# A change to a kernel

A Trainium2 kernel in raw Bass. Each change is traced through the code before it is run; then its result is given, and at the end why.

## The inputs

From the reference program:

~~~python
kernel_name = 'mk_decoder_postln_d1_seqx_r8_0944d7'
~~~

The reference program's inputs, by name, type and shape:

~~~text
x: float32 [4, 256, 256]
ctx_1024: float32 [4, 256, 128]
L0_attn_wq: float32 [256, 256]
L0_attn_bq: float32 [256]
L0_attn_wk: float32 [256, 256]
L0_attn_bk: float32 [256]
L0_attn_wv: float32 [256, 256]
L0_attn_bv: float32 [256]
L0_attn_wg: float32 [256, 256]
L0_attn_bg: float32 [256]
L0_attn_wo: float32 [256, 256]
L0_attn_bo: float32 [256]
L0_attn_gn_w: float32 [256]
L0_attn_gn_b: float32 [256]
L0_attn_gamma: float32 [16]
L0_xattn_in_proj_w: float32 [256, 128]
L0_xattn_conv_w: float32 [256, 4]
L0_xattn_conv_b: float32 [256]
L0_xattn_x_proj_w: float32 [40, 256]
L0_xattn_dt_proj_w: float32 [256, 8]
L0_xattn_dt_proj_b: float32 [256]
L0_xattn_A_log: float32 [256, 16]
L0_xattn_D: float32 [256]
L0_ffn_Wg: float32 [8, 256]
L0_ffn_W1: float32 [896, 256]
L0_ffn_W2: float32 [256, 896]
L0_ffn_W3: float32 [896, 256]
L0_ffn_A1: float32 [8, 32, 256]
L0_ffn_B1: float32 [8, 896, 32]
L0_ffn_A2: float32 [8, 32, 896]
L0_ffn_B2: float32 [8, 256, 32]
L0_ffn_A3: float32 [8, 32, 256]
L0_ffn_B3: float32 [8, 896, 32]
~~~

## The kernel

This version passes the check below. Parts that the changes do not touch are left out, as marked.

~~~python
import concourse.bass as bass
from concourse import mybir
from contextlib import ExitStack
B, S, H = 4, 256, 256
P = 128
NT, NH2 = S // P, H // P
HEADS, DH = 16, 16
GH = P // DH
DI, DS, DR, DC = 256, 16, 8, 4
E, R, F = 8, 32, 896
FM = F // P
EPS = 1e-5
NR = 2 * E + 4
UN = 2
UNITS = 2 * DS // UN
CONSTS = 20 + E
VEC = {}
_at = 0
for _n, _w in (("bq", 2), ("bk", 2), ("bg", 2), ("gnw", 2), ("gnb", 2), ("cw", 2 * DC), ("cb", 2),
               ("dtb", 2), ("D", 2), ("alog", 2 * DS)):
    VEC[_n] = (_at, _at + _w)
    _at += _w
NVEC = _at
FFW = {}
_at = 0
for _n, _w in (("A1", 2 * 256), ("A3", 2 * 256), ("A2", FM * 256), ("W2", FM * H), ("B2", 2 * H)):
    FFW[_n] = (_at, _at + _w)
    _at += _w
NFFW = _at
SPLIT = ("W1", "W3", "B1", "B3")
BLOCK = F // 2
BLOCKS = len(SPLIT) * 2 * F // BLOCK
PER_W = 2 * F // BLOCK
SPLIT_ORDER = list(range(2 * PER_W)) + list(range(3 * PER_W, 4 * PER_W)) + list(range(2 * PER_W, 3 * PER_W))
FF_PIECES = [("W1",), ("W3",), ("A1", "A3"), (), ("A2",), (), ("W2",), ("B2",)]
PER = dict(
    x_in=16, xn_in=16, ctx_in=16, bc_out=16, b_in0=64, b_in1=64, c_in0=64, c_in1=64, y_out=16,
    gen_filled=21,
    conv_in=3, conv_step=6, conv_tanh=1, u_ready=1, dbl_ready=1, dt_parts=4, dt_exp=1, dt_log=1, dt_step=4,
    du_ready=1, decay_ready=2 * DS, drive_ready=UNITS, state_ready=UNITS, out_ready=UNITS, part_ready=UNITS,
    y_init=2, y_part=UNITS, yT_ready=1,
    q_ready=2, qm_ready=8, qd_ready=1, k_ready=2, gate_lin=2, gate_tanh=1, gate_ready=1, v_ready=4, kd_ready=1,
    kv_ready=1, sc_ready=8, av_done=8, gn_step=12, gn_pow=1, ro_lin=2, ro_ready=1, xb_ready=1,
    r1_ready=7, r1_pow=1, r1_shift=1, r2_shift=1, x1_ready=2, z_tanh=1, r2_ready=8, r2_pow=1, x2_ready=2, x2T_ready=2,
    lg_ready=1, lg_exp=1, rt_step=24,
    xf_filled=20, a_filled=2, rtT_ready=1, mk_ready=2, rw_ready=1, keep_ready=1, mk1_ready=1,
    xl_ready=1, am_ready=4, amh_ready=4, aml_ready=2, aml_pool=2,
    th_ready=14, s_ready=14, q3_ready=14, xs_ready=14, xsum_ready=7, xs_used=14, xsum_used=7,
    a2_ready=3, down_done=1, r3_ready=7, r3_pow=1, y_ready=2,
)
GIVEN = ("xs_used", "xsum_used", "xsum_ready", "r3_ready", "a2_ready", "xs_ready", "s_ready", "q3_ready", "y_out")
READ = dict(IN=("conv_in", 3), Q=("q_ready", 2), K=("k_ready", 2), V=("v_ready", 4), DBL=("dbl_ready", 1),
            KN=("kd_ready", 1), DT=("dt_parts", 4), GATE=("gate_lin", 2), KV=("kv_ready", 1))
FIRST = ("IN", "Q", "DBL", "DT", "K", "V", "KN", "GATE", "KV")
LATER = ("IN", "Q", "K", "V", "DBL", "KN", "DT", "GATE", "KV")
GEN_END = [("sc_ready", i + 1) for i in range(8)] + [("gn_step", 6), ("gn_step", 9), ("r1_ready", 1), ("r2_ready", 2)]
G_SC = len(LATER)
(G_MEAN, G_VAR, G_OUT, G_Y) = range(G_SC + 8, G_SC + 12)
def order(b):
    return FIRST if isinstance(b, int) else LATER
MAIN = [(0, 0), (1, 0), (0, 1), (1, 1), (2, 0), (3, 0), (2, 1), (3, 1), (4, 0), (5, 0), (4, 1), (5, 1), (6, 0), (6, 1)]
XF = [("xl_ready", 1), ("lg_ready", 1), ("rtT_ready", 1), ("mk_ready", 1), ("mk_ready", 2), ("rw_ready", 1)] + [("q3_ready", n + 1) for n in range(len(MAIN))]
X_X2, X_LG, X_RT, X_MK, X_MD, X_RW, X_MAIN = range(7)
XF_BANK = [1, 0, 2, 0, 2, 0] + [(m + 1) % 2 for m, _ in MAIN]
SPLITS = {0: 0, 1: 2, 2: 4, 3: 6, 7: 8, 9: 10, 11: 12, 12: 14}
SCANS = [[0], [1], [2], [3, 4], [5], [6], [7], [8, 9], [10], [11, 12], [13, 14], [15], [], []]
PARTS = ((0, 0), (0, 1), (1, 0))
AM_ORDER = [0, 2, 1, 3]
LAG = 2
def decoder_layer(nc, x, xT, ctxT, vec, rows, gamma, wattn, wssm, wdt, wroute, wff, wsp, out):
    f32 = mybir.dt.float32
    f32r = mybir.dt.float32r
    ALU = mybir.AluOpType
    ACT = mybir.ActivationFunctionType
    AX = mybir.AxisListType
    with ExitStack() as ctx:
        def sb(name, *shape, dtype=f32):
            return ctx.enter_context(nc.sbuf_tensor(name, list(shape), dtype))
        def ps(name, *shape):
            return ctx.enter_context(nc.psum_tensor(name, list(shape), f32))
        pow_dram = nc.dram_tensor("pow_dram", (HEADS, P, 2 * P), f32, kind="Internal").ap()
        bc_dram = nc.dram_tensor("bc_dram", (B, 2 * DS, S), f32, kind="Internal").ap()
        vec_sb = sb("vec_sb", P, NVEC)
        rows_sb = sb("rows_sb", P, 2, H)
        bv_row, bo_row = (rows_sb[:, i, :] for i in range(2))
        wattn_sb = sb("wattn_sb", P, 5, 2, H)
        wq, wk, wv, wg, wo = (wattn_sb[:, i] for i in range(5))
        wssm_sb = sb("wssm_sb", P, DI + 2 * (DR + 2 * DS))
        w_in = wssm_sb[:, 0:DI]
        w_xp = wssm_sb[:, DI:].rearrange("p (j r) -> p j r", j=2)
        wdt_sb = sb("wdt_sb", DR, DI)
        wroute_sb = sb("wroute_sb", P, 2, E)
        wff_sb = sb("wff_sb", P, NFFW)
        def ffw(name, t):
            a, b_ = FFW[name]
            return wff_sb[:, a:b_].rearrange("p (t n) -> p t n", t=t)
        A1, A3, B2 = (ffw(n, 2) for n in ("A1", "A3", "B2"))
        A2, W2 = ffw("A2", FM), ffw("W2", FM)
        def v_(name):
            a, b_ = VEC[name]
            return vec_sb[:, a:b_]
        wsplit = sb("wsplit", P, 2, len(SPLIT), 2, F, dtype=f32r)
        ident = sb("ident", P, P)
        headblk = sb("headblk", P, P)
        headavg = sb("headavg", P, P)
        bgh = sb("bgh", P, 2)
# ... lines 107 to 135 left out
        xn_sb = sb("xn_sb", P, NT, H)
        q_sb = sb("q_sb", P, 2, S)
        qm = sb("qm", P, 2, 4, P)
        qd = sb("qd", P, 2, P)
        kT = sb("kT", P, 2, S)
# ... lines 141 to 217 left out
        sem = {n: ctx.enter_context(nc.semaphore(n)) for n in PER}
        for n in ("w_vec", "w_rows", "w_gamma", "w_attn", "w_ssm", "w_dt", "w_route", "w_ff", "pow_out", "mask_in",
                  "pool_const", "dve_const", "act_const", "pow_step", "spread_const", "w_raw0", "w_raw1", "w_high", "w_low", "w_low_b3"):
            sem[n] = ctx.enter_context(nc.semaphore(n))
        block = ctx.enter_context(nc.Block())
        def need(eng, name, b, n):
            value = b * PER[name] + n
            if not (isinstance(value, int) and value == 0):
                eng.wait_ge(sem[name], value + (name in GIVEN))
        def of(ap, b):
            return ap[b] if isinstance(b, int) else ap[bass.ds(b, 1)].squeeze(0)
        def v3(ap, n):
            return ap.rearrange("p (t n) -> p t n", n=n)
        def batches(eng, stage):
            stage(0, None)
            with eng.Fori(1, B) as b:
                stage(b, b - 1)
            stage(None, B - 1)
        @block.sync
        def _(sp):
# ... lines 238 to 248 left out
            sp.wait_ge(sem["pow_step"], 9)
            sp.dma_start(pow_dram, powrow.unsqueeze(1).broadcast_to([HEADS, P, 2 * P])).then_inc(sem["pow_out"], 16)
            sp.wait_ge(sem["pow_out"], 16)
            sp.dma_start(dmask[:], bass.AP(tensor=pow_dram.tensor, offset=P - 1,
                                           ap=[[2 * P - 1, P], [2 * P * P, HEADS], [1, P]])).then_inc(sem["mask_in"], 16)
            for t in range(2):
                sp.dma_start(qdec[:, t], bass.AP(tensor=pow_dram.tensor, offset=t * GH * 2 * P * P + P,
                                                 ap=[[2 * P * P, GH], [2 * P, DH], [1, P]])).then_inc(sem["mask_in"], 16)
            sp.dma_start(wroute_sb[:], wroute).then_inc(sem["w_route"], 16)
            def spread(b):
# ... lines 259 to 278 left out
            def reload(b):
                need(sp, "gen_filled", b - 1, LATER.index("IN") + 1)
                sp.dma_start(ctx_sb[:], of(ctxT, b)).then_inc(sem["ctx_in"], 16)
                need(sp, "gen_filled", b - 1, LATER.index("GATE") + 1)
                sp.dma_start(xT_sb[:], of(xT, b)).then_inc(sem["x_in"], 16)
                need(sp, "r1_ready", b - 1, 1)
                sp.dma_start(xn_sb[:], of(x, b)).then_inc(sem["xn_in"], 16)
            def store(fb):
                need(sp, "y_ready", fb, 2)
                sp.dma_start(of(out, fb), yo[:]).then_inc(sem["y_out"], 16)
# ... lines 289 to 299 left out
        def _(pool):
# ... lines 301 to 303 left out
            pool.memset(ident[:], 0.0).then_inc(pc, 1)
            pool.memset(headblk[:], 1.0).then_inc(pc, 1)
            pool.memset(mhalf[:], -0.5).then_inc(pc, 1)
            pool.memset(decay[:], 0.0).then_inc(pc, 1)
            pool.wait_ge(pc, 5)
            pool.affine_select(out=ident[:], in_=ident[:], compare_op=ALU.not_equal, fill=1.0, base=0,
                               pattern=[[-1, P]], channel_multiplier=1).then_inc(pc, 1)
            blk = headblk[:].rearrange("p (g r) -> p g r", r=DH)
            pool.affine_select(out=blk, in_=blk, compare_op=ALU.is_ge, fill=0.0, base=0,
                               pattern=[[-DH, GH], [0, DH]], channel_multiplier=1).then_inc(pc, 1)
            pool.memset(spread_raw, 0.0).then_inc(pc, 1)
            pool.wait_ge(pc, 8)
            pool.affine_select(out=blk, in_=blk, compare_op=ALU.is_ge, fill=0.0, base=DH - 1,
                               pattern=[[DH, GH], [0, DH]], channel_multiplier=-1).then_inc(pc, 1)
            pool.memset(vpad[:], 0.0).then_inc(pc, 1)
            pool.memset(geps[:], 0.0).then_inc(pc, 1)
            for e_ in range(E):
                pool.memset(slots8[:, e_:e_ + 1], float(E - e_)).then_inc(pc, 1)
            for i in range(8):
                view = spread_raw[:, min(i, 2 + i % 2 + 2) * P:(min(i, 2 + i % 2 + 2) + 1) * P].rearrange("q (e r) -> q e r", r=R)
                step, base = (-1, -(E * (i // 2) + 4 * (i % 2))) if i < 4 else (0, -(2 * E + i - 4))
                if i == 6:
                    pool.wait_ge(pc, 17 + E)
                pool.affine_select(out=view, in_=view, compare_op=ALU.not_equal, fill=1.0, base=base,
                                   pattern=[[step, 4], [0, R]], channel_multiplier=1).then_inc(pc, 1)
            pool.wait_ge(pc, 19 + E)
            pool.tensor_scalar_mul(headavg[:], headblk[:], 1.0 / DH).then_inc(pc, 1)
            def drive_unit(b, i):
                j, c = i % 2, i // 2
                if i == 0:
                    need(pool, "du_ready", b, 1)
                if j == 0:
                    need(pool, f"b_in{c % 2}", b, 16 * (c // 2 + 1))
                need(pool, "state_ready", b, max(i - 1, 0))
                pool.tensor_tensor(drive[:, i % 2], du[:, j].unsqueeze(1).broadcast_to([P, UN, S]),
                                   brow[:, c % 2], ALU.mult).then_inc(sem["drive_ready"], 1)
            def add_part(b, i):
                j = i % 2
                if i == 0:
                    need(pool, "y_init", b, 2)
                need(pool, "part_ready", b, i + 1)
                if i >= 2:
                    need(pool, "y_part", b, i - 1)
                pool.tensor_tensor(yT[:, j], yT[:, j], part[:, i % 2], ALU.add).then_inc(sem["y_part"], 1)
            def split_low(blocks):
                for k in blocks:
                    w, c = SPLIT_ORDER[k] // PER_W, SPLIT_ORDER[k] % PER_W
                    cs = slice(c * BLOCK, (c + 1) * BLOCK)
                    pool.wait_ge(sem["w_high"], k + 1)
                    pool.tensor_tensor(wflat[:, 1, w, cs], raw[w % 2][:, cs], wflat[:, 0, w, cs], ALU.subtract
                                       ).then_inc(sem["w_low"], 1)
            def bias(b):
                need(pool, "q_ready", b, 2)
                if isinstance(b, int):
                    pool.wait_ge(sem["mask_in"], 48)
                    pool.wait_ge(sem["w_rows"], 16)
                pool.tensor_tensor(qd[:], q_sb[:, :, P:], qdec[:], ALU.mult).then_inc(sem["qd_ready"], 1)
                need(pool, "xn_in", b, 16)
                pool.tensor_tensor(xb[:], xn_sb[:], bo_row.unsqueeze(1).broadcast_to([P, NT, H]), ALU.add
                                   ).then_inc(sem["xb_ready"], 1)
            def root(b, src, dst, ready, n, done):
                need(pool, ready, b, n)
                pool.tensor_tensor(dst[:], src[:], mhalf[:], ALU.pow).then_inc(sem[done], 1)
            def stage(b, fb):
                if b is not None and not isinstance(b, int):
                    bias(b)
                if b is not None:
                    need(pool, "dt_step", b, 4)
                    pool.tensor_tensor(du[:], delta[:], u[:], ALU.mult).then_inc(sem["du_ready"], 1)
                    drive_unit(b, 0)
                    drive_unit(b, 1)
                    if isinstance(b, int):
                        bias(b)
                if fb is not None:
                    need(pool, "am_ready", fb, 4)
                    pool.tensor_tensor(mkT[:, 1], mkT[:, 0], mkT[:, 1], ALU.add).then_inc(sem["mk1_ready"], 1)
                    for i in (2, 3):
                        need(pool, "amh_ready", fb, i + 1)
                        slot = AM_ORDER[i]
                        pool.tensor_tensor(am[:, 1, slot], am_full[:, slot], am[:, 0, slot], ALU.subtract
                                           ).then_inc(sem["aml_pool"], 1)
                for n, (m, k) in enumerate(MAIN):
                    if b is not None:
                        if n == 7:
                            root(b, gvar, grs, "gn_step", 9, "gn_pow")
                        if n == 11:
                            root(b, ve, rs, "r1_ready", 7, "r1_pow")
                        for i in SCANS[n]:
                            if i + 2 < UNITS:
                                drive_unit(b, i + 2)
                            if fb is not None:
                                add_part(b, i)
                        if fb is None and n - 1 in SPLITS and SPLITS[n - 1] < 2 * PER_W:
                            split_low(range(SPLITS[n - 1], SPLITS[n - 1] + 2))
                        if n == 8:
                            need(pool, "ro_lin", b, 2)
                            need(pool, "gate_ready", b, 1)
                            pool.tensor_tensor(ro[:], rlin[:], gate[:], ALU.mult).then_inc(sem["ro_ready"], 1)
                    if fb is not None:
                        need(pool, "q3_ready", fb, n + 1)
                        if n == 0:
                            need(pool, "rw_ready", fb, 1)
                        need(pool, "xs_used", fb, max(n - 3, 0))
                        need(pool, "xsum_ready", fb, MAIN[n - 4][0] + 1 if n >= 4 else 0)
                        pool.tensor_tensor(xs[:, n % 4], fq[:, n % 2], rwT[:, k], ALU.mult).then_inc(sem["xs_ready"], 1)
                    if fb is not None:
                        if k == 1:
                            first = MAIN.index((m, 0))
                            need(pool, "xs_ready", fb, n + 1)
                            need(pool, "xsum_used", fb, max(m - 1, 0))
                            pool.tensor_tensor(xsum[:, m % 2], xs[:, first % 4], xs[:, n % 4], ALU.add
                                               ).then_inc(sem["xsum_ready"], 1)
                    if b is not None and n == 13:
                        root(b, ve, rs, "r2_ready", 8, "r2_pow")
                        if fb is None:
                            split_low(range(3 * PER_W, BLOCKS))
                if fb is not None:
                    root(fb, ve3, rs3, "r3_ready", 7, "r3_pow")
# ... lines 422 to 424 left out
        def _(act):
# ... lines 426 to 428 left out
            act.wait_ge(sem["pool_const"], 1)
            def decays(b, i):
                j, c = i % 2, i // 2
                if i == 0:
                    need(act, "dt_step", b, 4)
                need(act, "state_ready", b, max(i - 1, 0))
                for n in range(UN):
                    s_ = c * UN + n
                    act.activation(decay[:, i % 2, n, 1:], delta[:, j, 1:], ACT.Exp, scale=nega[:, j, s_:s_ + 1]
                                   ).then_inc(sem["decay_ready"], 1)
            def bank(b, name):
                i = order(b).index(name)
                need(act, "gen_filled", b, i + 1)
                return v3(gen[i % 2][:], S)
            def conv_input(b):
                g = bank(b, "IN")
                act.activation(xpad[:, :, DC - 1:], g, ACT.Copy).then_inc(sem["conv_in"], 1)
                for j in range(2):
                    act.activation(cv[:, j], g[:, j], ACT.Identity, bias=cbh[:, j:j + 1],
                                   scale=cwh[:, j, DC - 1:DC]).then_inc(sem["conv_in"], 1)
            def conv_tanh(b):
                need(act, "conv_step", b, 6)
                act.activation(cth, cv[:], ACT.Tanh).then_inc(sem["conv_tanh"], 1)
            def queries(b):
                g = bank(b, "Q")
                need(act, "qd_ready", b, 0)
                for t in range(2):
                    act.activation(q_sb[:, t], g[:, t], ACT.Identity, bias=v_("bq")[:, t:t + 1]).then_inc(sem["q_ready"], 1)
            def keys(b):
                g = bank(b, "K")
                for t in range(2):
                    act.activation(kT[:, t], g[:, t], ACT.Identity, bias=v_("bk")[:, t:t + 1]).then_inc(sem["k_ready"], 1)
            def low_rank(b):
                g = bank(b, "DBL")
                need(act, "bc_out", b, 0)
                act.activation(dbl[:], g[0:DR + 2 * DS, 0], ACT.Copy).then_inc(sem["dbl_ready"], 1)
            def positive(b, g):
                for j in range(2):
                    act.activation(dt_pos[:, j], g[:, j], ACT.Relu, bias=v_("dtb")[:, j:j + 1]).then_inc(sem["dt_parts"], 1)
# ... lines 468 to 479 left out
            def gate_linear(b):
                g = bank(b, "GATE")
                for t in range(2):
                    act.activation(glin[:, t], g[:, t], ACT.Identity, bias=bgh[:, t:t + 1], scale=0.5
                                   ).then_inc(sem["gate_lin"], 1)
            def gate_tanh(b):
                need(act, "gate_lin", b, 2)
                act.activation(gth[:], glin[:], ACT.Tanh).then_inc(sem["gate_tanh"], 1)
            def start_y(b):
                for j in range(2):
                    act.activation(yT[:, j], u[:, j], ACT.Copy, scale=v_("D")[:, j:j + 1]).then_inc(sem["y_init"], 1)
            def normed(b, src, dst, ready, done):
                need(act, ready, b, 1)
                for t in range(NT):
                    act.activation(dst[:, t], src[:, t], ACT.Identity, bias=nm[:, t:t + 1], scale=rs[:, t:t + 1]
                                   ).then_inc(sem[done], 1)
            def am_high(fb, which):
                for i in which:
                    need(act, "am_ready", fb, i + 1)
                    act.activation(am[:, 0, AM_ORDER[i]], am_full[:, AM_ORDER[i]], ACT.Copy).then_inc(sem["amh_ready"], 1)
            def masked(b, i):
                t, chunk = i // 4, i % 2
                need(act, "gen_filled", b, G_SC + i - 1 if i >= 2 else 0)
                if i == 0:
                    need(act, "q_ready", b, 2)
                for h in range(4):
                    row = DH * (4 * (i // 2 % 2) + h)
                    last = act.activation(qm[:, i % 2, h], q_sb[:, t, chunk * P:(chunk + 1) * P], ACT.Copy,
                                          scale=headblk[:, row:row + 1])
                last.then_inc(sem["qm_ready"], 1)
            def split_high(blocks):
                for k in blocks:
                    w, c = SPLIT_ORDER[k] // PER_W, SPLIT_ORDER[k] % PER_W
                    cs = slice(c * BLOCK, (c + 1) * BLOCK)
                    if c == 0:
                        act.wait_ge(sem[f"w_raw{w % 2}"], 16 * (w // 2 + 1))
                    act.activation(wflat[:, 0, w, cs], raw[w % 2][:, cs], ACT.Copy).then_inc(sem["w_high"], 1)
            def first(b):
                conv_input(b)
                conv_tanh(b)
                queries(b)
                low_rank(b)
                softplus(b)
                keys(b)
                act.wait_ge(sem["pool_const"], CONSTS)
                decays(b, 0)
                decays(b, 1)
                gate_linear(b)
                gate_tanh(b)
                masked(b, 0)
                masked(b, 1)
                start_y(b)
                act.activation(spreadw[:].rearrange("q i p -> q (i p)"), spread_raw, ACT.Copy).then_inc(sem["spread_const"], 1)
            def later(b, fb):
# ... lines 534 to 540 left out
                    act.activation(x2T, xf[XF_BANK[X_X2]][:], ACT.Copy).then_inc(sem["x2T_ready"], 1)
                    act.activation(x2s[:, 0], xf[XF_BANK[X_X2]][:], ACT.Copy).then_inc(sem["x2T_ready"], 1)
                if b is not None:
                    conv_tanh(b)
                    keys(b)
                    masked(b, 0)
                if fb is not None:
                    need(act, "rt_step", fb, 2)
                    act.activation(le[:], lg[:], ACT.Exp).then_inc(sem["lg_exp"], 1)
                if b is not None:
                    low_rank(b)
                    softplus(b)
                    masked(b, 1)
                    gate_linear(b)
                need(act, "xf_filled", fb, X_RT + 1)
                act.activation(rtT[:], xf[XF_BANK[X_RT]][0:NR, 0], ACT.Copy).then_inc(sem["rtT_ready"], 1)
                need(act, "a2_ready", fb, 0)
                for i in range(2):
                    need(act, "xf_filled", fb, X_MK + i + 1)
                    act.activation(mkT[:, i], xf[XF_BANK[X_MK + i]][:], ACT.Copy).then_inc(sem["mk_ready"], 1)
                need(act, "xf_filled", fb, X_RW + 1)
                need(act, "xs_ready", fb, 0)
                act.activation(rwT[:], xf[XF_BANK[X_RW]][:], ACT.Copy).then_inc(sem["rw_ready"], 1)
                am_high(fb, (0, 1))
                if b is not None:
                    gate_tanh(b)
                    decays(b, 0)
                    decays(b, 1)
                am_high(fb, (2, 3))
                if b is not None:
                    start_y(b)
            def stage(b, fb):
                if fb is None:
                    first(b)
                else:
                    later(b, fb)
                for n in range(len(MAIN)):
                    if fb is not None:
                        need(act, "xf_filled", fb, X_MAIN + n + 1)
                        need(act, "s_ready", fb, max(n - 1, 0))
                        act.activation(fth[:, n % 2], xf[XF_BANK[X_MAIN + n]][:, 0], ACT.Tanh, scale=0.5
                                       ).then_inc(sem["th_ready"], 1)
                    if b is not None:
                        if n < 3:
                            masked(b, 2 * n + 2)
                            masked(b, 2 * n + 3)
                        for i in SCANS[n]:
                            if i + 2 < UNITS:
                                decays(b, i + 2)
                        if n == 7:
                            need(act, "gn_step", b, 12)
                            for t in range(2):
                                act.activation(rlin[:, t], ret[:, t], ACT.Identity, bias=gshift[:, t:t + 1],
                                               scale=gscale[:, t:t + 1]).then_inc(sem["ro_lin"], 1)
                        if fb is None and n in SPLITS:
                            split_high(range(SPLITS[n], SPLITS[n] + 2))
                        if fb is None and SPLITS.get(n - 2, -1) + 2 in (PER_W, 2 * PER_W):
                            k = SPLITS[n - 2] + 2
                            act.wait_ge(sem["w_low"], k)
                            i = k // PER_W + 1
                            act.dma_start(raw[i % 2], wsp[i]).then_inc(sem[f"w_raw{i % 2}"], 16)
                        if n == 12:
                            normed(b, r1, x1, "r1_shift", "x1_ready")
                            need(act, "x1_ready", b, 2)
                            act.activation(zth[:], x1[:], ACT.Tanh, scale=0.5).then_inc(sem["z_tanh"], 1)
                    if fb is not None and n == 4:
                        need(act, "r3_ready", fb, 0)
                        need(act, "y_out", fb, 0)
                        act.activation(keep[:], x2[:], ACT.Copy).then_inc(sem["keep_ready"], 1)
                if b is not None:
                    need(act, "keep_ready", b, 0)
                    normed(b, r2, x2, "r2_shift", "x2_ready")
            batches(act, stage)
        @block.tensor
        def _(pe):
            def mm(o, l, r, **kw):
                return pe.matmul(o, l, r, skip_group_check=True, **kw)
            def gen_free(b, i):
                readers = [READ[name] for name in order(b)] + GEN_END
                if i >= 2:
                    name, n = readers[i - 2]
                    need(pe, name, b, n)
                else:
                    last = max(k for k in range(len(readers)) if k % 2 == i % 2)
                    need(pe, readers[last][0], b, 0)
            def xf_free(fb, i):
                before = [k for k in range(i) if XF_BANK[k] == XF_BANK[i]]
                if before:
                    name, n = XF[before[-1]]
                    need(pe, name, fb, n)
                else:
                    need(pe, ("q3_ready", "q3_ready", "r3_ready")[XF_BANK[i]], fb, 0)
            def gen_bank(b, name, n):
                i = order(b).index(name)
                gen_free(b, i)
                return v3(gen[i % 2][:], n)
            def project(b, name, w):
                g = gen_bank(b, name, S)
                for t in range(2):
                    for k in range(2):
                        last = mm(g[:, t], w[:, k, t * P:(t + 1) * P], xT_sb[:, k], start=(k == 0), stop=(k == 1))
                last.then_inc(sem["gen_filled"], 1)
            def context(b):
                need(pe, "ctx_in", b, 16)
                g = gen_bank(b, "IN", S)
                for j in range(2):
                    last = mm(g[:, j], w_in[:, j * P:(j + 1) * P], ctx_sb[:], start=True, stop=True)
                last.then_inc(sem["gen_filled"], 1)
            def low_rank(b):
                g = gen_bank(b, "DBL", S)
                need(pe, "u_ready", b, 1)
                for j in range(2):
                    last = mm(g[0:DR + 2 * DS, 0], w_xp[:, j], u[:, j], start=(j == 0), stop=(j == 1))
                last.then_inc(sem["gen_filled"], 1)
            def step_size(b):
                g = gen_bank(b, "DT", S)
                need(pe, "dbl_ready", b, 1)
                for j in range(2):
                    last = mm(g[:, j], wdt_sb[:, j * P:(j + 1) * P], dbl[0:DR, :], start=True, stop=True)
                last.then_inc(sem["gen_filled"], 1)
            def token_values(b):
                g = gen_bank(b, "V", H)
                for t in range(NT):
                    for k in range(2):
                        last = mm(g[:, t], xT_sb[:, k, t * P:(t + 1) * P], wv[:, k], start=(k == 0), stop=(k == 1))
                last.then_inc(sem["gen_filled"], 1)
            def token_keys(b):
                g = gen_bank(b, "KN", H)
                need(pe, "k_ready", b, 2)
                for t in range(2):
                    last = pe.transpose(g[:, 0, t * P:(t + 1) * P], kT[:, t, 0:P], ident[:])
                last.then_inc(sem["gen_filled"], 1)
            def chunk_state(b):
                g = gen_bank(b, "KV", P)
                need(pe, "kd_ready", b, 1)
                need(pe, "v_ready", b, 4)
                for t in range(2):
                    for p_ in range(2):
                        last = mm(g[:, t], kd[:, t * P:(t + 1) * P], vpad[:, 0, p_, t * P:(t + 1) * P],
                                  start=(p_ == 0), stop=(p_ == 1))
                last.then_inc(sem["gen_filled"], 1)
            def add_states(b, i):
                need(pe, "out_ready", b, i + 1)
                terms = (state, part)[i % 2]
                mm(acc[:, i % 2], ident[:], terms[:, 0], start=(i == 0), stop=False).then_inc(sem["part_ready"], 1)
                mm(acc[:, i % 2], ident[:], terms[:, 1], start=False, stop=(i >= UNITS - 2)).then_inc(sem["y_part"], 1)
            def base(fb, n):
# ... lines 688 to 694 left out
                for half in range(2):
                    for t in range(2):
                        for i, (wp, xp) in enumerate(PARTS):
                            mm(xf[XF_BANK[X_MAIN + n]][:, half], wsplit[:, wp, half, t, m * P:(m + 1) * P], x2s[:, xp, t],
                               start=(half == 0 and t == 0 and i == 0), stop=False)
            def hidden(fb, n):
                m, k = MAIN[n]
# ... lines 702 to 704 left out
                fs_ = slice(m * P, (m + 1) * P)
                if k == 0 and n > 0:
                    base(fb, n)
                for half in range(2):
# ... lines 709 to 712 left out
                    for t in range(2):
                        for wp, xp in PARTS:
                            last = mm(o[:, half], wsplit[:, wp, 2 + half, t, fs_], am[:, xp, 2 * half + k, t], start=False,
                                      stop=(t == 1 and wp == 1))
                last.then_inc(sem["xf_filled"], 1)
            def shrink(fb, n):
                m, k = MAIN[n]
                need(pe, "xs_ready", fb, n + 1)
                if n == 0:
                    need(pe, "am_ready", fb, 4)
                for t in range(2):
                    last = mm(a2p[k][:, t], A2[:, m, t * P:(t + 1) * P], xs[:, n % 4], start=(m == 0 and t == 0),
                              stop=(m == FM - 1))
                last.then_inc(sem["xs_used"], 1)
                if k == 1:
                    need(pe, "xsum_ready", fb, m + 1)
                    if m == 0:
                        need(pe, "r3_ready", fb, 0)
                    for t in range(NT):
                        last = mm(acc[:, t], xsum[:, m % 2, t * P:(t + 1) * P], W2[:, m], start=(m == 0 and t == 0),
                                  stop=False)
                    last.then_inc(sem["xsum_used"], 1)
            def spread_rows(fb, i):
                xf_free(fb, i)
                for t in range(2):
                    last = mm(xf[XF_BANK[i]][:, t], spreadw[:, 2 * (i - X_MK) + t], rtT[:], start=True, stop=True)
                last.then_inc(sem["xf_filled"], 1)
            def scores(b, i):
                t, chunk, g = i // 4, i % 2, i // 2
                gen_free(b, G_SC + i)
                if i == 0:
                    need(pe, "k_ready", b, 2)
                need(pe, "qm_ready", b, i + 1)
                cs = slice(chunk * P, (chunk + 1) * P)
                mm(gen[(G_SC + i) % 2][:].rearrange("p (h i) -> p h i", h=4), kT[:, t, cs], qm[:, i % 2],
                   start=True, stop=True).then_inc(sem["gen_filled"], 1)
            def values(b, i):
                t, chunk, g = i // 4, i % 2, i // 2
                need(pe, "sc_ready", b, i + 1)
                if i == 0:
                    need(pe, "ro_lin", b, 0)
                    need(pe, "v_ready", b, 4)
                cs = slice(chunk * P, (chunk + 1) * P)
                for p_ in range(2):
                    for pair in range(2):
                        w = 2 * (g % 2) + pair
                        last = mm(ret[32 * w:32 * w + 32, t, cs], vpad[:, chunk, p_, t * P + 32 * w:t * P + 32 * w + 32],
                                  sc[:, i % 2, 2 * pair + p_], start=(t == 0 and chunk == 0 and p_ == 0),
                                  stop=(p_ == 1 and chunk == 0))
                if i % 4 == 3:
                    if i == 3:
                        need(pe, "kv_ready", b, 1)
                        need(pe, "qd_ready", b, 1)
                    last = mm(ret[:, t, P:], kv[:, t], qd[:, t], start=False, stop=True)
                last.then_inc(sem["av_done"], 1)
            def token_y(b):
                gen_free(b, G_Y)
                need(pe, "yT_ready", b, 1)
                g = v3(gen[G_Y % 2][:], H)
                for t in range(NT):
                    for j in range(2):
                        last = pe.transpose(g[:, t, j * P:(j + 1) * P], yT[:, j, t * P:(t + 1) * P], ident[:])
                last.then_inc(sem["gen_filled"], 1)
            def expert_inputs(half, w):
                for t in range(2):
                    for k in range(2):
                        last = mm(a2p[half][:, t], w[:, k, t * P:(t + 1) * P], x2T[:, k], start=(k == 0), stop=(k == 1))
                last.then_inc(sem["a_filled"], 1)
            def first(b):
                pe.wait_ge(sem["w_ssm"], 16)
                context(b)
                pe.wait_ge(sem["w_attn"], 16)
                need(pe, "x_in", b, 16)
                project(b, "Q", wq)
                low_rank(b)
                pe.wait_ge(sem["w_dt"], 16)
                step_size(b)
                project(b, "K", wk)
                token_values(b)
                pe.wait_ge(sem["pool_const"], CONSTS)
                token_keys(b)
                project(b, "GATE", wg)
                chunk_state(b)
# ... lines 796 to 845 left out
            def stage(b, fb):
                if fb is None:
                    first(b)
                else:
                    later(b, fb)
                for n in range(len(MAIN)):
                    if fb is not None and n == len(MAIN) - 1:
                        shrink(fb, n - LAG)
                    if fb is not None:
                        hidden(fb, n)
                    if b is not None and 1 <= n <= 4:
                        values(b, 2 * n - 2)
                    if b is not None and n < 4 and (n > 0 or fb is None):
                        scores(b, 2 * n)
                    if fb is not None and n >= LAG:
                        shrink(fb, n - LAG + (n == len(MAIN) - 1))
                    if b is not None and n == len(MAIN) - 1:
                        token_y(b)
                    if b is not None:
                        if 1 <= n <= 4:
                            values(b, 2 * n - 1)
                        if n < 4:
                            if n > 0 or fb is None:
                                scores(b, 2 * n + 1)
                        if n == 5:
                            gen_free(b, G_MEAN)
                            need(pe, "gn_step", b, 5)
                            mm(gen[G_MEAN % 2][:, 0:4], headavg[:], gmv[:].rearrange("p t s -> p (t s)"), start=True, stop=True
                               ).then_inc(sem["gen_filled"], 1)
                        if n == 6:
                            gen_free(b, G_VAR)
                            need(pe, "gn_step", b, 8)
                            mm(gen[G_VAR % 2][:, 0:2], headavg[:], gsq[:], start=True, stop=True).then_inc(sem["gen_filled"], 1)
                        if fb is None:
                            for i in SCANS[n]:
                                add_states(b, i)
                        if n == 9:
                            gen_free(b, G_OUT)
                            need(pe, "ro_ready", b, 1)
                            g = v3(gen[G_OUT % 2][:], H)
                            for t in range(NT):
                                for k in range(2):
                                    last = mm(g[:, t], ro[:, k, t * P:(t + 1) * P], wo[:, k], start=(k == 0), stop=(k == 1))
                            last.then_inc(sem["gen_filled"], 1)
                if fb is not None:
                    shrink(fb, len(MAIN) - 1)
                    need(pe, "a2_ready", fb, 3)
                    for t in range(NT):
                        for k in range(2):
                            last = mm(acc[:, t], a2m[:, 0, k, t * P:(t + 1) * P], B2[:, k], start=False, stop=(k == 1))
                    last.then_inc(sem["down_done"], 1)
            batches(pe, stage)
        @block.vector
        def _(dve):
# ... lines 900 to 918 left out
            def bank(b, i, n):
                if isinstance(i, str):
                    i = order(b).index(i)
                need(dve, "gen_filled", b, i + 1)
                return v3(gen[i % 2][:], n)
            def conv(b):
                need(dve, "conv_in", b, 3)
                for k in range(DC - 1):
                    for j in range(2):
                        i = 2 * k + j
                        if i >= 2:
                            need(dve, "conv_step", b, i - 1)
                        dve.scalar_tensor_tensor(cv[:, j], xpad[:, j, k:k + S], cwh[:, j, k:k + 1], cv[:, j],
                                                 ALU.mult, ALU.add).then_inc(sem["conv_step"], 1)
                need(dve, "conv_tanh", b, 1)
                dve.scalar_tensor_tensor(u[:], cth, 1.0, cv[:], ALU.add, ALU.mult).then_inc(sem["u_ready"], 1)
            def token_values(b):
                g = bank(b, "V", H)
                pairs = lambda ap: ap.rearrange("p (w a d) -> p w a d", a=2, d=DH)
                for t in range(NT):
                    for p_ in range(2):
                        dve.tensor_tensor(pairs(vpad[:, t, p_])[:, :, p_], pairs(g[:, t])[:, :, p_],
                                          pairs(bv_row)[:, :, p_], ALU.add).then_inc(sem["v_ready"], 1)
            def token_keys(b):
                g = bank(b, "KN", H)
                heads = lambda ap: ap.rearrange("p (h d) -> p h d", d=DH)
                dve.tensor_tensor(heads(kd), heads(g[:, 0]), dmask[:, :, P - 1:P].broadcast_to([P, HEADS, DH]), ALU.mult
                                  ).then_inc(sem["kd_ready"], 1)
            def step_size(b):
                need(dve, "dt_exp", b, 1)
                dve.tensor_scalar(dt_w[:], dt_e, 1.0, -1.0, ALU.add, ALU.add).then_inc(sem["dt_step"], 1)
                need(dve, "dt_step", b, 1)
                dve.tensor_tensor(dt_w[:], dt_e, dt_w[:], ALU.subtract).then_inc(sem["dt_step"], 1)
                need(dve, "dt_step", b, 2)
                need(dve, "dt_log", b, 1)
                dve.tensor_tensor(dt_w[:], dt_w[:], dt_ln[:], ALU.add).then_inc(sem["dt_step"], 1)
                need(dve, "dt_step", b, 3)
                need(dve, "dt_parts", b, 4)
                dve.tensor_tensor(delta[:], dt_w[:], dt_pos[:], ALU.add).then_inc(sem["dt_step"], 1)
            def chunk_state(b):
                g = bank(b, "KV", P)
                dve.tensor_tensor(kv[:], g[:, 0:2], headblk[:].unsqueeze(1).broadcast_to([P, 2, P]), ALU.mult
                                  ).then_inc(sem["kv_ready"], 1)
            def gate_silu(b):
                need(dve, "gate_tanh", b, 1)
                dve.scalar_tensor_tensor(gate[:], gth[:], 1.0, glin[:], ALU.add, ALU.mult).then_inc(sem["gate_ready"], 1)
            def slot(b, i):
                return part if isinstance(b, int) and i % 2 else state
            def scan(b, i):
                flat = lambda ap: ap.rearrange("p n t -> p (n t)")
                need(dve, "decay_ready", b, UN * (i + 1))
                need(dve, "drive_ready", b, i + 1)
                if isinstance(b, int):
                    need(dve, "y_part", b, max(i - 1, 0))
                else:
                    need(dve, "part_ready", b, i)
                dve.tensor_tensor_scan(flat(slot(b, i)[:]), flat(decay[:, i % 2]), flat(drive[:, i % 2]), 0.0,
                                       ALU.mult, ALU.add).then_inc(sem["state_ready"], 1)
            def times_c(b, i):
                j, c = i % 2, i // 2
                if j == 0:
                    need(dve, f"c_in{c % 2}", b, 16 * (c // 2 + 1))
                need(dve, "state_ready", b, i + 1)
                dve.tensor_tensor(slot(b, i)[:], slot(b, i)[:], crow[:, c % 2], ALU.mult).then_inc(sem["out_ready"], 1)
            def pair(b, i):
                need(dve, "out_ready", b, i + 1)
                need(dve, "y_part", b, max(i - 1, 0))
                dve.tensor_tensor(part[:, i % 2], state[:, 0], state[:, 1], ALU.add
                                  ).then_inc(sem["part_ready"], 1)
            def decayed(b, i):
                need(dve, "gen_filled", b, G_SC + i + 1)
                need(dve, "av_done", b, max(i - 1, 0))
                h0 = 4 * (i // 2)
                dve.tensor_tensor(sc[:, i % 2], gen[(G_SC + i) % 2][:].rearrange("p (h i) -> p h i", h=4),
                                  dmask[:, h0:h0 + 4], ALU.mult).then_inc(sem["sc_ready"], 1)
            def masked_inputs(fb, which):
                for i in which:
                    slot = AM_ORDER[i]
                    need(dve, "mk_ready", fb, slot % 2 + 1)
                    dve.tensor_tensor(am_full[:, slot], a2p[slot // 2][:], mkT[:, slot % 2], ALU.mult
                                      ).then_inc(sem["am_ready"], 1)
            def norm_stats(b, src, st_, mv_, ve_, ready, n):
                need(dve, ready, b, n)
                for t in range(NT):
                    dve.bn_stats(st_[:, t], src[:, t]).then_inc(sem[ready], 1)
                need(dve, ready, b, n + 2)
                dve.memset(ve_[:], EPS).then_inc(sem[ready], 1)
                for t in range(NT):
                    dve.bn_aggr(mv_[:, t], st_[:, t]).then_inc(sem[ready], 1)
                need(dve, ready, b, n + 5)
                dve.tensor_tensor(ve_[:], mv_[:, :, 1], ve_[:], ALU.add).then_inc(sem[ready], 1)
            def norm_shift(b, mv_, rs_, nm_, pow_, done):
                need(dve, pow_, b, 1)
                dve.scalar_tensor_tensor(nm_[:], mv_[:, :, 0], -1.0, rs_[:], ALU.mult, ALU.mult).then_inc(sem[done], 1)
            def norm_apply(b, src, mv_, rs_, dst, pow_, done):
                need(dve, pow_, b, 1)
                for t in range(NT):
                    dve.tensor_scalar(dst[:, t], src[:, t], mv_[:, t, 0:1], rs_[:, t:t + 1], ALU.subtract, ALU.mult
                                      ).then_inc(sem[done], 1)
            def first(b):
                conv(b)
                step_size(b)
                dve.wait_ge(sem["w_rows"], 16)
                dve.wait_ge(sem["pool_const"], CONSTS)
                token_values(b)
                dve.wait_ge(sem["mask_in"], 48)
                token_keys(b)
                chunk_state(b)
                gate_silu(b)
            def later(b, fb):
                if b is not None:
                    conv(b)
                    token_values(b)
                need(dve, "x2T_ready", fb, 2)
                dve.tensor_tensor(x2s[:, 1], xf[XF_BANK[X_X2]][:], x2s[:, 0], ALU.subtract).then_inc(sem["xl_ready"], 1)
                route(fb, 0)
                if b is not None:
                    token_keys(b)
                route(fb, 1)
                if b is not None:
                    step_size(b)
                    chunk_state(b)
                need(dve, "a_filled", fb, 2)
                dve.wait_ge(sem["w_low"], BLOCKS - PER_W)
                masked_inputs(fb, (0, 1))
                for i in range(2):
                    need(dve, "amh_ready", fb, i + 1)
                    slot = AM_ORDER[i]
                    dve.tensor_tensor(am[:, 1, slot], am_full[:, slot], am[:, 0, slot], ALU.subtract
                                      ).then_inc(sem["aml_ready"], 1)
                if b is not None:
                    gate_silu(b)
                masked_inputs(fb, (2, 3))
            def split_low(blocks):
                for k in blocks:
                    w, c = SPLIT_ORDER[k] // PER_W, SPLIT_ORDER[k] % PER_W
                    cs = slice(c * BLOCK, (c + 1) * BLOCK)
                    dve.wait_ge(sem["w_high"], k + 1)
                    dve.tensor_tensor(wflat[:, 1, w, cs], raw[w % 2][:, cs], wflat[:, 0, w, cs], ALU.subtract
                                      ).then_inc(sem["w_low_b3"], 1)
            def stage(b, fb):
                if fb is None:
                    first(b)
                else:
                    later(b, fb)
                for n in range(len(MAIN)):
                    units = SCANS[n] if b is not None else []
                    if units:
                        scan(b, units[0])
                    if b is not None and n < 4:
                        decayed(b, 2 * n)
                    if units:
                        times_c(b, units[0])
                    if fb is not None:
                        o = xf[XF_BANK[X_MAIN + n]]
                        need(dve, "th_ready", fb, n + 1)
                        dve.scalar_tensor_tensor(fs[:, n % 2], fth[:, n % 2], 1.0, o[:, 0], ALU.add, ALU.mult
                                                 ).then_inc(sem["s_ready"], 1)
                    if units and fb is not None:
                        pair(b, units[0])
                    if fb is not None:
                        need(dve, "s_ready", fb, n + 1)
                        need(dve, "xs_ready", fb, max(n - 1, 0))
                        dve.tensor_tensor(fq[:, n % 2], fs[:, n % 2], o[:, 1], ALU.mult).then_inc(sem["q3_ready"], 1)
                    if b is not None and n < 4:
                        decayed(b, 2 * n + 1)
                    for i in units[1:]:
# ... lines 1086 to 1089 left out
                    if b is not None:
# ... lines 1091 to 1098 left out
                        if n == 5:
                            need(dve, "gen_filled", b, G_MEAN + 1)
                            dve.tensor_tensor(gavg[:], gen[G_MEAN % 2][:, 0:4].rearrange("p (t s) -> p t s", t=2), geps[:],
                                              ALU.add).then_inc(sem["gn_step"], 1)
# ... lines 1103 to 1106 left out
                        if n == 6:
                            need(dve, "gen_filled", b, G_VAR + 1)
                            dve.tensor_tensor(gvar[:], gen[G_VAR % 2][:, 0:2], gavg[:, :, 1], ALU.add).then_inc(sem["gn_step"], 1)
                        if n == 7:
# ... lines 1111 to 1158 left out
            def second_input(fb, k):
                need(dve, "xs_used", fb, len(MAIN) - 1 + k)
                need(dve, "mk1_ready", fb, 1)
                dve.tensor_tensor(a2m[:, k], a2p[k][:], mkT[:, k], ALU.mult).then_inc(sem["a2_ready"], 1)
            def route(b, part_):
                step = [2 * part_]
                def did(ins):
                    step[0] += 1
                    ins.then_inc(sem["rt_step"], 1)
                    need(dve, "rt_step", b, step[0])
# ... lines 1169 to 1198 left out
def kernel(**inputs):
# ... lines 1200 to 1205 left out
    def cols(m):
        m = m.reshape(m.shape[0], -1)
        return m.reshape(-1, P, m.shape[1]).transpose(1, 0, 2).reshape(P, -1)
# ... lines 1209 to 1228 left out
    args = [nc.dram_tensor(k, v.shape, mybir.dt.from_np(v.dtype), kind="ExternalInput").ap() for k, v in arrays.items()]
    out = nc.dram_tensor("out_y", (B, P, NT, H), mybir.dt.float32, kind="ExternalOutput").ap()
# ... lines 1231 to 1234 left out
~~~

## The check

Each version is built for the chip and then run in the instruction-level simulator with its race detector on. The run must end, and the outputs must be finite and agree with the reference within bounds. A version can fail by a data race, a semaphore race, a deadlock, NaN or inf, wrong values, a read of memory that it has not written, or a refusal by the build. The simulator fills memory that was never written with NaN and refuses most reads of bytes that still belong to an earlier tile. The race detector takes semaphore waits and drains, with what follows from them, as order. Queue order serves between TensorE's matmuls and transposes, except in the row-tile case below; on another engine it does not order a compute instruction's write after an earlier compute instruction's read, whatever the distance. It also counts as data races, when nothing orders them, two engines on one PSUM bank and 32-partition quadrant, reads included; two matmuls from different row tiles of one tiling mode into one bank and quadrant; and two Pool instructions in which different Q7 cores both read or both write the same 16 partitions, the cores being counted from each operand's start partition. A wait on an engine's compute instruction covers its earlier compute instructions. Most reads of SBUF or PSUM bytes last written under another tensor's name are refused, padding included.

## Change 1, to the kernel above

~~~diff
--- before.py
+++ after.py
@@ -39,7 +39,7 @@
     conv_in=3, conv_step=6, conv_tanh=1, u_ready=1, dbl_ready=1, dt_parts=4, dt_exp=1, dt_log=1, dt_step=4,
     du_ready=1, decay_ready=2 * DS, drive_ready=UNITS, state_ready=UNITS, out_ready=UNITS, part_ready=UNITS,
     y_init=2, y_part=UNITS, yT_ready=1,
-    q_ready=2, qm_ready=8, qd_ready=1, k_ready=2, gate_lin=2, gate_tanh=1, gate_ready=1, v_ready=4, kd_ready=1,
+    q_ready=2, qm_ready=6, qm_pool=2, qd_ready=1, k_ready=2, gate_lin=2, gate_tanh=1, gate_ready=1, v_ready=4, kd_ready=1,
     kv_ready=1, sc_ready=8, av_done=8, gn_step=12, gn_pow=1, ro_lin=2, ro_ready=1, xb_ready=1,
     r1_ready=7, r1_pow=1, r1_shift=1, r2_shift=1, x1_ready=2, z_tanh=1, r2_ready=8, r2_pow=1, x2_ready=2, x2T_ready=2,
     lg_ready=1, lg_exp=1, rt_step=24,
@@ -65,6 +65,7 @@
 SPLITS = {0: 0, 1: 2, 2: 4, 3: 6, 7: 8, 9: 10, 11: 12, 12: 14}
 SCANS = [[0], [1], [2], [3, 4], [5], [6], [7], [8, 9], [10], [11, 12], [13, 14], [15], [], []]
 PARTS = ((0, 0), (0, 1), (1, 0))
+POOL_MASKED = (2, 3)
 AM_ORDER = [0, 2, 1, 3]
 LAG = 2
 def decoder_layer(nc, x, xT, ctxT, vec, rows, gamma, wattn, wssm, wdt, wroute, wff, wsp, out):
@@ -364,6 +365,12 @@
             def root(b, src, dst, ready, n, done):
                 need(pool, ready, b, n)
                 pool.tensor_tensor(dst[:], src[:], mhalf[:], ALU.pow).then_inc(sem[done], 1)
+            def masked(b, i):
+                t, chunk, h0 = i // 4, i % 2, 4 * (i // 2 % 2)
+                need(pool, "gen_filled", b, G_SC + i - 1)
+                pool.tensor_tensor(qm[:, i % 2], q_sb[:, t, chunk * P:(chunk + 1) * P].unsqueeze(1).broadcast_to([P, 4, P]),
+                                   headblk[:].rearrange("p (h d) -> p h d", d=DH)[:, h0:h0 + 4, 0:1].broadcast_to([P, 4, P]),
+                                   ALU.mult).then_inc(sem["qm_pool"], 1)
             def stage(b, fb):
                 if b is not None and not isinstance(b, int):
                     bias(b)
@@ -374,6 +381,9 @@
                     drive_unit(b, 1)
                     if isinstance(b, int):
                         bias(b)
+                    else:
+                        for i in POOL_MASKED:
+                            masked(b, i)
                 if fb is not None:
                     need(pool, "am_ready", fb, 4)
                     pool.tensor_tensor(mkT[:, 1], mkT[:, 0], mkT[:, 1], ALU.add).then_inc(sem["mk1_ready"], 1)
@@ -391,6 +401,9 @@
                         for i in SCANS[n]:
                             if i + 2 < UNITS:
                                 drive_unit(b, i + 2)
+                            if n == 0 and fb is None:
+                                for k_ in POOL_MASKED:
+                                    masked(b, k_)
                             if fb is not None:
                                 add_part(b, i)
                         if fb is None and n - 1 in SPLITS and SPLITS[n - 1] < 2 * PER_W:
@@ -565,10 +578,9 @@
                 if b is not None:
                     gate_tanh(b)
                     decays(b, 0)
+                am_high(fb, (2, 3))
+                if b is not None:
                     decays(b, 1)
-                am_high(fb, (2, 3))
-                if b is not None:
-                    start_y(b)
             def stage(b, fb):
                 if fb is None:
                     first(b)
@@ -578,12 +590,16 @@
                     if fb is not None:
                         need(act, "xf_filled", fb, X_MAIN + n + 1)
                         need(act, "s_ready", fb, max(n - 1, 0))
+                        if n == 0 and b is not None:
+                            need(act, "gate_ready", b, 1)
                         act.activation(fth[:, n % 2], xf[XF_BANK[X_MAIN + n]][:, 0], ACT.Tanh, scale=0.5
                                        ).then_inc(sem["th_ready"], 1)
                     if b is not None:
-                        if n < 3:
+                        if n in (1, 2):
                             masked(b, 2 * n + 2)
                             masked(b, 2 * n + 3)
+                        if n == 0 and fb is not None:
+                            start_y(b)
                         for i in SCANS[n]:
                             if i + 2 < UNITS:
                                 decays(b, i + 2)
@@ -742,7 +758,10 @@
                 gen_free(b, G_SC + i)
                 if i == 0:
                     need(pe, "k_ready", b, 2)
-                need(pe, "qm_ready", b, i + 1)
+                if i in POOL_MASKED:
+                    need(pe, "qm_pool", b, POOL_MASKED.index(i) + 1)
+                else:
+                    need(pe, "qm_ready", b, i + 1 - sum(k < i for k in POOL_MASKED))
                 cs = slice(chunk * P, (chunk + 1) * P)
                 mm(gen[(G_SC + i) % 2][:].rearrange("p (h i) -> p h i", h=4), kT[:, t, cs], qm[:, i % 2],
                    start=True, stop=True).then_inc(sem["gen_filled"], 1)
@@ -1046,9 +1065,9 @@
                     slot = AM_ORDER[i]
                     dve.tensor_tensor(am[:, 1, slot], am_full[:, slot], am[:, 0, slot], ALU.subtract
                                       ).then_inc(sem["aml_ready"], 1)
+                masked_inputs(fb, (2, 3))
                 if b is not None:
                     gate_silu(b)
-                masked_inputs(fb, (2, 3))
             def split_low(blocks):
                 for k in blocks:
                     w, c = SPLIT_ORDER[k] // PER_W, SPLIT_ORDER[k] % PER_W
~~~

### Trace

1. The hunks in order.
- `PER`: `qm_ready` goes from 8 to 6, and `qm_pool=2` is added. Semaphores are created from `PER`.
- `POOL_MASKED = (2, 3)` is added.
- Pool gains `masked(b, i)`, which reads `q_sb` and `headblk`, writes `qm[:, i % 2]` and increments `qm_pool`.
- Pool stage calls it for i = 2, 3. The call follows `drive_unit(b, 1)` in looped batches and follows `drive_unit(b, 2)` at n = 0 of batch 0.
- ACT `later`: `am_high(fb, (2, 3))` now precedes `decays(b, 1)`, and `start_y` leaves.
- ACT stage: a wait on `gate_ready` precedes the first `fth`; `masked` runs for n = 1, 2 only; `start_y` (`yT`, `y_init`) runs at n = 0 when `fb` exists.
- PE `scores` chooses between `qm_pool` and `qm_ready`.
- DVE `later`: `masked_inputs(fb, (2, 3))` moves before `gate_silu`.

2. Counts. ACT now makes masks 0, 1, 4, 5, 6, 7, which are increments 1 to 6 per batch. `scores` waits for i + 1 minus the number of Pool masks below i: i=0 gives 1, i=1 gives 2, i=4 gives 5-2=3, i=7 gives 8-2=6. For i=2 and 3 it waits for `qm_pool` 1 and 2. At b=3 the bases are 18 and 6, matching 6 and 2 increments per batch. Neither name is in `GIVEN`, so no extra one is added. The counts agree.

3. Operands of Pool `masked`. The output `qm[:, i % 2]` is [128,4,128]. `q_sb[:, t, chunk*P:...]` is [128,128], becoming [128,1,128] and then [128,4,128]. `headblk` viewed as [128,8,16] and sliced 4:8, 0:1 gives [128,4,1], broadcast to [128,4,128]. For i=2, h0 = 4*(1%2) = 4, so the columns are 64, 80, 96, 112. The ACT form used `DH * (4 * (i // 2 % 2) + h)`, the same columns. For i=3, chunk is 1 and h0 is again 4. All operands are f32 in SBUF from partition 0, so each Q7 core keeps to its own 16 partitions and PSUM is not touched. The operands are legal and the products unchanged.

4. Are the inputs written and visible? Pool built `headblk` itself and later passed `pool.wait_ge(pc, 19 + E)` before making `headavg`, which covers the affine selects. For `q_sb`, `bias(b)` runs first on Pool in both kinds of batch and waits for `q_ready` 2. Both inputs are ordered.

5. Could Pool overwrite a `qm` slot still in use? Mask 2 waits for `gen_filled` at 9+2-1=10, which is scores(0), the slot 0 reader. Mask 3 waits for 11, which is scores(1). Scores(0) had itself waited for ACT's mask 0, so the two writers are ordered too. In the other direction ACT's mask 4 waits for `gen_filled` 12, scores(2), and that waited for `qm_pool` 1; mask 5 waits for 13, scores(3), after `qm_pool` 2. Next batch, mask 0 waits for `b * 21`, past all fills. Slots close in both directions.

6. `q_sb` has a second Pool reader later than `qd`. The next `queries` waits for the earlier `qd_ready`, which does not cover that later read. Is a Pool mask read still open there? ACT has by then executed mask 5 of the earlier batch, whose `gen_filled` wait follows scores(3), hence `qm_pool` 2 and both Pool reads. That wait closes it.

7. Deadlock in batch 0. Pool n=0: `drive_unit(0, 2)` waits for `state_ready` 1. DVE's scan(0) needs decays(0) and drive(0), both issued earlier. Mask 2 then waits for scores(0), whose bank needs `gate_lin` 2 and whose operand needs `qm_ready` 1, both from ACT's `first`. Scores(1) needs `kv_ready` 1 and `qm_ready` 2. None waits for a later Pool instruction. PE's n=1 scores(2) and scores(3) then find `qm_pool` 1 and 2, with `sc_ready` 1 and 2 from DVE's n=0.

8. Deadlock in a middle batch. Pool now waits for scores(0) and scores(1) before producing `mk1_ready` and `aml_pool`. PE's main loop skips those two scores at n=0 when `fb` exists (`n > 0 or fb is None`), so they belong in PE's `later`, whose body is left out. Their printed conditions are `gate_lin`, `kv_ready`, `k_ready` and ACT masks 0 and 1. ACT issues `gate_linear` after mask 1, and DVE issues `chunk_state` before `masked_inputs`. The Pool products delayed serve `second_input` and hidden(2), which is in the main loop. No printed line forms a cycle; the exact place of the scores in `later` is not printed.

9. ACT and DVE order in `later`. ACT: am_high(0,1), `gate_tanh`, decays(0), am_high(2,3), decays(1). DVE: masked inputs 0, 1, two subtractions waiting for `amh_ready` 1 and 2, masked inputs 2, 3, then `gate_silu` waiting for `gate_tanh`. Am_high(2,3) waits for `am_ready` 3 and 4, which no longer lie behind `gate_silu`. The main-loop `gate_ready` wait on ACT is met because `gate_silu` needs only earlier ACT work. Decays(1) still fills the second slot before DVE's scan(1) at n=1. No cycle.

10. What did the old position of `gate_silu` protect? `am_ready` 4 formerly implied that `gth` and `glin` had been read. The allocations are left out, so `fth` may share storage with one of them. ACT now waits for `gate_ready` directly before the first `fth` write. DVE's `fs` follows `th_ready` 1, and Pool's `xs` follows `q3_ready`, so both inherit it. The next `gate_linear` writes `glin` after that same ACT wait. `gate`'s Pool reader still waits for `gate_ready`. Other aliases cannot be judged.

11. `start_y` moved. Pool's add_part(0) waits for `y_init` 2. ACT reaches `start_y` after `xf_filled` for hidden(0), `gate_ready` and one `fth`. Hidden(0) reads slots 0 and 2 of `am`, whose low parts DVE makes, so it is not held by Pool's n=0 add. DVE's pair(0) needs `y_part` of the earlier batch only. The old `yT` was read by token_y, fill 21, which ACT passed through mask 0's `b * 21`. The read of `u` precedes, on ACT, the next `conv_tanh` that DVE waits for before rewriting `u`. Batch 0 keeps `start_y` in `first`; the last stage has `b` None and runs none. Each batch gets exactly two increments.

12. ACT masks 4 to 7 at n = 1, 2. Mask 4 waits for scores(2), issued by PE at n=1 after hidden(1) and values(0). Hidden(1) is also what ACT's own `fth` waits for just before, so there is no inversion. Mask 6 at n=2 waits for scores(4), by the same pattern.

13. Weighing. The riskiest new access is Pool's write of `qm` between two ACT writers. It is closed by `need(pool, "gen_filled", b, G_SC + i - 1)` on one side and by PE's `qm_pool` waits on the other. The remaining doubt is shared storage and the order inside PE's `later`, neither printed. The forecast is a pass.

Verdict before the run: it passes the check (chance of passing: 85 in 100).

### Result

The version passed the check.

## Why change 1 passed

A near version failed with a semaphore race:

~~~text
SemaphoreRace: PE (I-1875) waits for semaphore $129 qm_ready >= 12, which can be met by Pool (I-500) (incremented it to 12) and also by Activation (I-1201) (incremented it to 13): on hardware the wait may pass after either.
~~~

From that version to this one (the hunks that bear on the fault; 4 others are left out):

~~~diff
--- before.py
+++ after.py
@@ -40,5 +40,5 @@
     du_ready=1, decay_ready=2 * DS, drive_ready=UNITS, state_ready=UNITS, out_ready=UNITS, part_ready=UNITS,
     y_init=2, y_part=UNITS, yT_ready=1,
-    q_ready=2, qm_ready=8, qd_ready=1, k_ready=2, gate_lin=2, gate_tanh=1, gate_ready=1, v_ready=4, kd_ready=1,
+    q_ready=2, qm_ready=6, qm_pool=2, qd_ready=1, k_ready=2, gate_lin=2, gate_tanh=1, gate_ready=1, v_ready=4, kd_ready=1,
     kv_ready=1, sc_ready=8, av_done=8, gn_step=12, gn_pow=1, ro_lin=2, ro_ready=1, xb_ready=1,
     r1_ready=7, r1_pow=1, r1_shift=1, r2_shift=1, x1_ready=2, z_tanh=1, r2_ready=8, r2_pow=1, x2_ready=2, x2T_ready=2,
@@ -370,5 +371,5 @@
                 pool.tensor_tensor(qm[:, i % 2], q_sb[:, t, chunk * P:(chunk + 1) * P].unsqueeze(1).broadcast_to([P, 4, P]),
                                    headblk[:].rearrange("p (h d) -> p h d", d=DH)[:, h0:h0 + 4, 0:1].broadcast_to([P, 4, P]),
-                                   ALU.mult).then_inc(sem["qm_ready"], 1)
+                                   ALU.mult).then_inc(sem["qm_pool"], 1)
             def stage(b, fb):
                 if b is not None and not isinstance(b, int):
@@ -755,5 +759,8 @@
                 if i == 0:
                     need(pe, "k_ready", b, 2)
-                need(pe, "qm_ready", b, i + 1)
+                if i in POOL_MASKED:
+                    need(pe, "qm_pool", b, POOL_MASKED.index(i) + 1)
+                else:
+                    need(pe, "qm_ready", b, i + 1 - sum(k < i for k in POOL_MASKED))
                 cs = slice(chunk * P, (chunk + 1) * P)
                 mm(gen[(G_SC + i) % 2][:].rearrange("p (h i) -> p h i", h=4), kT[:, t, cs], qm[:, i % 2],
~~~

The easiest place to break is the handover of masks between two engines. PE's `scores(b, 3)` reads `qm[:, 1]`, written by Pool, while Activation goes on with mask 4.

The near version counted both writers in `qm_ready`, 8 per batch. The wait `>= 12` is 8 + 4, so `scores` with i = 3 in batch 1. Pool's mask 3 should bring 12. Activation's mask 4 waits only for `gen_filled` 9 + 4 - 1 = 12 in the batch, which is `scores(2)`. That needed mask 2, not mask 3. Mask 4 can therefore finish first and supply the twelfth increment; PE would then read a slot that Pool has not finished. The message names exactly this pair, Pool to 12 and Activation to 13.

Here Pool's `.then_inc(sem["qm_pool"], 1)` has a semaphore of its own, and PE waits on it by `POOL_MASKED.index(i) + 1`. Activation alone raises `qm_ready`, to 6 per batch, with waits of `i + 1 - sum(k < i for k in POOL_MASKED)`: 1, 2, 3, 4, 5, 6. Each count has one in-order producer. The rule, that a wait must not be satisfiable by different unordered increments, comes from the message and the check. Harm on a chip follows from the code and is not run.

The trace in hindsight. The forecast was right. Steps 2 and 5 carry the result: the counts recount to 1 to 6 on `qm_ready` and 1, 2 on `qm_pool`, and the `gen_filled` waits of 10, 11, 12 and 13 are `scores(0)` to `scores(3)`. The trace did not ask whether two engines could meet one wait, which is the risk that the near version hit; its counts imply the separation without saying so. Step 8 rested on the unprinted place of the first scores in PE's `later`, and step 10 on unprinted allocations. The pass settles both doubts for the simulator only.

To carry over. When part of a chain of writes moves to another engine, check for every wait whether an increment from the other engine can fill the count before the intended one; slot-reuse waits that order the buffers may still leave the two increments unordered.
